# A change to a kernel

A Trainium2 kernel in Tile for eight cores. Each change is traced through the code before it is run; then its result is given, and at the end why.

## The inputs

From the reference program:

~~~python
kernel_name = 'mk_seq_preln_d1_jaxref_r8_926a77'
~~~

The reference program's inputs, by name, type and shape, before any split over the cores:

~~~text
L0_attn_hidden_states: bfloat16 [8, 512, 256]
L0_attn_wq: bfloat16 [256, 256]
L0_attn_wk: bfloat16 [256, 256]
L0_attn_wv: bfloat16 [256, 256]
L0_attn_wo: bfloat16 [256, 256]
L0_attn_rel_pos: bfloat16 [127, 8]
L0_ffn_w_gate_up: bfloat16 [2048, 256]
L0_ffn_w_proj: bfloat16 [256, 1024]
~~~

## The kernel

This version passes the check below.

~~~python
import math
import numpy as np
import ml_dtypes
import concourse.bass as bass
import concourse.tile as tile
from concourse import mybir
F32 = mybir.dt.float32
BF16 = mybir.dt.bfloat16
ALU = mybir.AluOpType
ACT = mybir.ActivationFunctionType
AX = mybir.AxisListType
ENG = mybir.EngineType
S = 512
D = 256
NH = 32
HD = 8
NJ = 8
SQ8 = math.sqrt(8.0)
KAPPA = 2.4
BAND = 252
ND = 4
NB = 4
GROUP = [list(range(8))]
def input_shard_spec():
    ax = ("core_a", "core_b", "hbm")
    return {
        "L0_attn_hidden_states": (ax, None, None),
        "L0_ffn_w_gate_up": (ax, None),
        "L0_ffn_w_proj": (None, ax),
    }
def _constants():
    q = np.arange(512)
    par = (np.arange(128) // 32) % 2
    kc = np.zeros((128, 512), np.float32)
    sm = np.zeros((16, 642), np.float32)
    for g in range(4):
        kc[32 * g + 8:32 * g + 16] = -2.0
        kc[32 * g + 16:32 * g + 24] = 1.0
        for r in range(2):
            for c in range(4):
                kc[32 * g + 24 + 4 * r + c] = (q // 128) == c
    for kind in range(2):
        for r in range(2):
            for c in range(4):
                p = 8 * kind + 4 * r + c
                for g in range(4):
                    sm[p, 32 * g + 24 + 4 * r + c] = 1.0
                sm[p, 128:640] = (q > c * 128 + 189) if kind == 0 else (q < c * 128 - 62)
                sm[p, 640] = float(r == 1)
                sm[p, 641] = 1.0 if r == 0 else -1.0
    ea = np.zeros((128, 132), np.float32)
    ea[:, 0:128] = np.eye(128)
    ea[:, 128] = np.where((np.arange(128) % 32) // 8 == 1, 0.0, -3e38)
    ea[:, 129] = par == 0
    ea[:, 130] = par == 1
    j = np.arange(380)
    sel = np.zeros((128, 380), np.float32)
    sel[np.clip(252 - j, 0, 126), j] = 1.0
    eb = np.concatenate([sel, np.eye(128)[::-1]], axis=1)
    k2 = np.stack([kc * (par == 0)[:, None], kc * (par == 1)[:, None]], axis=1)
    bf = ml_dtypes.bfloat16
    return sm.astype(bf), ea.astype(bf), eb.astype(bf), kc.astype(bf), k2.astype(bf)
def kernel(tc, ins, outs):
    nc = tc.nc
    V, A, T, G = nc.vector, nc.scalar, nc.tensor, nc.gpsimd
    x_in = ins["L0_attn_hidden_states"]
    out = outs[0]
    sm_np, ea_np, eb_np, kc_np, k2_np = _constants()
    sm_d = nc.inline_tensor(sm_np, name="csm")
    ea_d = nc.inline_tensor(ea_np, name="cea")
    eb_d = nc.inline_tensor(eb_np, name="ceb")
    kc_d = nc.inline_tensor(kc_np, name="ckc")
    k2_d = nc.inline_tensor(k2_np, name="ck2")
    scr_k = nc.dram_tensor("scr_k", [128, S], BF16)
    scr_q = nc.dram_tensor("scr_q", [4, 128, S], BF16)
    brow_d = nc.dram_tensor("brow_scratch", [1, 384], BF16)
    with (
        tc.sbuf_pool(name="persist", bufs=1) as pp,
        tc.sbuf_pool(name="work", bufs=2) as wk,
        tc.sbuf_pool(name="epool", bufs=28) as ep,
        tc.psum_pool(name="ps_s", bufs=2) as ps,
        tc.psum_pool(name="ps_v", bufs=1) as pv,
        tc.psum_pool(name="ps_m", bufs=3) as pm,
        tc.manual_schedule(engines={ENG.PE, ENG.DVE, ENG.Activation, ENG.Pool, ENG.SP}),
    ):
        x = pp.tile([128, 4, D], BF16, name="x")
        wraw = {}
        def load_x(h):
            nc.sync.dma_start(out=x[:, 2 * h:2 * h + 2, :],
                              in_=x_in[0, 256 * h:256 * h + 256, :].rearrange("(t p) d -> p t d", p=128))
        def load_w(n, e):
            wraw[n] = pp.tile([128, 2, D], BF16, name="raw_" + n)
            e.dma_start(out=wraw[n][:], in_=ins["L0_attn_" + n][:, :].rearrange("(c p) d -> p c d", p=128))
        ea = pp.tile([128, 132], BF16, name="ea")
        eb = pp.tile([128, 508], BF16, name="eb")
        kconst = pp.tile([128, S], BF16, name="kconst")
        sm = pp.tile([16, 642], BF16, name="sm")
        rp = pp.tile([127, HD], BF16, name="rp")
        rp16 = pp.tile([16, HD], BF16, name="rp16")
        rpa = ins["L0_attn_rel_pos"][:, :]
        load_w("wk", nc.scalar)
        nc.scalar.dma_start(out=ea[:], in_=ea_d[:, :])
        load_x(0)
        load_w("wq", nc.sync)
        load_x(1)
        nc.sync.dma_start(out=rp16[:], in_=bass.AP(rpa.tensor, 0, [[126 * HD, 2], [0, 8], [1, HD]]))
        nc.sync.dma_start(out=sm[:], in_=sm_d[:, :])
        nc.sync.dma_start(out=kconst[:], in_=kc_d[:, :])
        nc.sync.dma_start(out=rp[:], in_=rpa)
        nc.sync.dma_start(out=eb[:], in_=eb_d[:, :])
        load_w("wv", nc.sync)
        load_w("wo", nc.sync)
        wg = pp.tile([128, 2, D], BF16, name="wg")
        nc.sync.dma_start(out=wg[:], in_=ins["L0_ffn_w_gate_up"][:, :].rearrange("(c p) d -> p c d", p=128))
        wpj = pp.tile([128, 2, 128], BF16, name="wpj")
        nc.sync.dma_start(out=wpj[:], in_=ins["L0_ffn_w_proj"][:, :].rearrange("(c p) d -> p c d", p=128))
        ident = ea[:, 0:128]
        flip = eb[:, 380:508]
        wz = pp.tile([128, 512], BF16, name="wz")
        V.memset(wz[:], 0.0)
        def warm(n, cols=512):
            p = pv.tile([128, 512], F32, name="v")
            for _ in range(n):
                T.matmul(p[:, 0:cols], wz[:, 0:128], wz[:, 0:cols], start=True, stop=True)
        wqT = pp.tile([128, 2, ND, 4, 32], BF16, name="wqT")
        wkT = pp.tile([128, 2, ND, 4, 32], BF16, name="wkT")
        V.memset(wkT[:].bitcast(F32), 0.0)
        V.memset(wqT[:].bitcast(F32), 0.0)
        neghalf = pp.tile([128, 4], F32, name="neghalf")
        G.memset(neghalf[:], -0.5)
        half = pp.tile([128, 2], F32, name="half")
        G.memset(half[:], 0.5)
        erow = pp.tile([1, 384], BF16, name="erow")
        G.memset(erow[:], 0.0)
        vaug = pp.tile([128, 4, NH, 32], BF16, name="vaug")
        ones = pp.tile([128, 1], BF16, name="ones")
        def ln_stats(src, n, pre):
            st = wk.tile([128, n, 6], F32, name=pre + "st")
            mv = wk.tile([128, n, 2], F32, name=pre + "mv")
            ve = wk.tile([128, n], F32, name=pre + "ve")
            for t in range(n):
                V.bn_stats(out=st[:, t, :], in_=src[:, t, :])
            for t in range(n):
                V.bn_aggr(out=mv[:, t, :], in_=st[:, t, :])
            V.tensor_scalar(out=ve[:], in0=mv[:, :, 1], scalar1=1e-5, scalar2=None, op0=ALU.add)
            return mv, ve
        def ln_pow(ve, n, pre):
            rs = wk.tile([128, n], F32, name=pre + "rs")
            G.tensor_tensor(out=rs[:], in0=ve[:], in1=neghalf[:, 0:n], op=ALU.pow)
            return rs
        def ln_norm(src, n, dst, mv, rs):
            for t in range(n):
                V.tensor_scalar(out=dst[:, t, :], in0=src[:, t, :], scalar1=mv[:, t, 0:1],
                                scalar2=rs[:, t:t + 1], op0=ALU.subtract, op1=ALU.mult)
        def wtr(src):
            p = pm.tile([128, 2, D], BF16, name="m")
            for c in range(2):
                for o in range(2):
                    T.transpose(p[:, c, o * 128:(o + 1) * 128], src[:, o, c * 128:(c + 1) * 128], ident)
            return p
        def pad_copy(p, dst, o):
            A.copy(out=dst[:, :, :, :, o:o + 8].rearrange("p c j g d -> p c (j g) d"),
                   in_=p[:, :, 0:32 * ND].rearrange("p c (n d) -> p c n d", d=8))
        warm(6)
        xn = pp.tile([128, 4, D], BF16, name="xn")
        xnT = pp.tile([128, 2, S], BF16, name="xnT")
        sqs = wk.tile([128, 2, D], F32, name="sqs")
        kn = pp.tile([128, 2], F32, name="kn")
        for c in range(2):
            A.activation(out=sqs[:, c, :], in_=wraw["wk"][:, c, :], func=ACT.Square, accum_out=kn[:, c:c + 1])
        mv0, ve0 = ln_stats(x[:, 0:2, :], 2, "a")
        rs0 = ln_pow(ve0, 2, "a")
        G.tensor_tensor(out=kn[:], in0=kn[:], in1=half[:], op=ALU.pow)
        lm = pp.tile([128, 3], F32, name="lm")
        V.tensor_copy(out=lm[:], in_=ea[:, 128:131])
        lim = lm[:, 0:1]
        fr = pp.tile([16, 1], F32, name="fr")
        V.tensor_reduce(out=fr[:], in_=rp16[:], axis=AX.X, op=ALU.add)
        V.tensor_scalar(out=fr[:], in0=fr[:], scalar1=SQ8 / HD, scalar2=None, op0=ALU.mult)
        fh = pp.tile([16, 1], BF16, name="fh")
        V.tensor_copy(out=fh[:], in_=fr[:])
        ln_norm(x[:, 0:2, :], 2, xn[:, 0:2, :], mv0, rs0)
        fb = pp.tile([16, 1], F32, name="fb")
        V.tensor_tensor(out=fb[:], in0=fh[:], in1=sm[:, 641:642], op=ALU.mult)
        wqs = pp.tile([128, 2, D], BF16, name="raw_wqs")
        for c in range(2):
            V.tensor_scalar(out=wqs[:, c, :], in0=wraw["wq"][:, c, :], scalar1=kn[:, c:c + 1], scalar2=KAPPA,
                            op0=ALU.mult, op1=ALU.mult)
        fs = pp.tile([16, 1], F32, name="fs")
        V.scalar_tensor_tensor(out=fs[:], in0=sm[:, 640:641], scalar=fr[:], in1=fb[:], op0=ALU.mult, op1=ALU.add)
        dense = pp.tile([128, 3, 2, 128], BF16, name="dense")
        pwk = wtr(wraw["wk"])
        pad_copy(pwk, wkT, 0)
        pwq = wtr(wraw["wq"])
        pad_copy(pwq, wqT, 0)
        A.copy(out=dense[:, 0], in_=pwk[:, :, 128:256])
        A.copy(out=dense[:, 1], in_=pwq[:, :, 128:256])
        warm(2)
        xp0 = ps.tile([128, 2, 256], BF16, name="s")
        for t in range(2):
            for c in range(2):
                T.transpose(xp0[:, c, t * 128:(t + 1) * 128], xn[:, t, c * 128:(c + 1) * 128], ident)
        V.tensor_copy(out=xnT[:, :, 0:256], in_=xp0[:])
        selT = pp.tile([16, 128], BF16, name="selT")
        V.tensor_scalar(out=selT[:], in0=sm[:, 0:128], scalar1=fs[:], scalar2=None, op0=ALU.mult)
        r = pp.tile([127, 1], F32, name="r")
        V.tensor_reduce(out=r[:], in_=rp[:], axis=AX.X, op=ALU.add)
        st1 = wk.tile([128, 2, 6], F32, name="st1")
        V.bn_stats(out=st1[:, 0, :], in_=x[:, 2, :])
        rh = pp.tile([127, 2], BF16, name="rh")
        V.tensor_copy(out=rh[:, 0:1], in_=r[:])
        warm(1, 256)
        pwqs = wtr(wqs)
        qconst = pp.tile([128, S], BF16, name="qconst")
        pqc = ps.tile([128, S], F32, name="s")
        T.matmul(pqc[:], selT[:], sm[:, 128:640], start=True, stop=True)
        pad_copy(pwqs, wqT, 8)
        pad_copy(pwqs, wqT, 16)
        A.copy(out=qconst[:], in_=pqc[:])
        warm(1, 256)
        G.memset(vaug[:].rearrange("p t h d -> p (t h d)").bitcast(F32), 0.0)
        G.memset(vaug[:, :, :, 8:9], 1.0)
        G.memset(ones[:], 1.0)
        qa = [pp.tile([128, S], BF16, name=f"qa{j}") for j in range(ND)]
        qall = pp.tile([128, NJ - ND, S], BF16, name="qall")
        ka = [pp.tile([128, 2, S], BF16, name=f"ka{j}") for j in range(ND)]
        kd2 = pp.tile([128, 2, NJ - ND, S], BF16, name="kd2")
        qd = pp.tile([128, 4, S], BF16, name="qd")
        def qa_of(j):
            return qa[j] if j < ND else qall[:, j - ND, :]
        def ka_of(j, par):
            return ka[j][:, par, :] if j < ND else kd2[:, par, j - ND, :]
        def proj_mm(j, isq, lo, n):
            w = (wqT if isq else wkT)
            p = pm.tile([128, n], F32, name="m")
            for c in range(2):
                T.matmul(p[:], w[:, c, j, :, :].rearrange("p g d -> p (g d)"), xnT[:, c, lo:lo + n],
                         start=(c == 0), stop=(c == 1))
            return p
        def proj_ev(p, j, isq, lo, n):
            if isq:
                V.scalar_tensor_tensor(out=qa[j][:, lo:lo + n], in0=p[:], scalar=lim, in1=qconst[:, lo:lo + n],
                                       op0=ALU.max, op1=ALU.add)
            else:
                kt = wk.tile([128, n], BF16, name="kt")
                V.tensor_tensor(out=kt[:], in0=p[:], in1=kconst[:, lo:lo + n], op=ALU.add)
                for par in range(2):
                    if j < 2:
                        V.tensor_scalar(out=ka[j][:, par, lo:lo + n], in0=kt[:], scalar1=lm[:, 1 + par:2 + par],
                                        scalar2=None, op0=ALU.mult)
                    else:
                        G.tensor_tensor(out=ka[j][:, par, lo:lo + n], in0=kt[:],
                                        in1=ea[:, 129 + par:130 + par].broadcast_to([128, n]), op=ALU.mult)
        band = pp.tile([128, BAND], BF16, name="band")
        wvT = pp.tile([128, 2, D], BF16, name="wvT")
        woT = pp.tile([128, 2, D], BF16, name="woT")
        ctxn = pp.tile([128, 4, D], BF16, name="ctxn")
        rcs = pp.tile([128, 4, NJ, 4, 1], F32, name="rcs")
        h1 = pp.tile([128, 4, D], F32, name="h1")
        wall = pp.tile([128, 8, 768], BF16, name="wall")
        class Grp:
            pass
        units, glist = [], []
        order = [(0, 256, 0), (256, 256, 0), (0, 256, 1)]
        order += [(128 * b, 128, j) for b in range(NB) for j in range(2 if b < 2 else 1, NJ)]
        for q0, Q, j in order:
            g = Grp()
            g.q0, g.Q, g.j, g.es, g.units = q0, Q, j, {}, []
            g.done = q0 // 128 if j == NJ - 1 else None
            nch = 512 // Q
            for cp in range(4 // nch):
                for gp in range(2):
                    g.units.append(len(units))
                    units.append((g, gp, [cp * nch + k for k in range(nch)]))
            glist.append(g)
        NU = len(units)
        stiles = {}
        def qk(u, dummy=0):
            g, gp, cs = units[u]
            sp = ps.tile([128, 2, len(cs), g.Q], F32, name="s")
            if dummy:
                spf = sp[:].rearrange("p a b q -> p (a b q)")
                T.matmul(spf[:, 0:dummy], wz[:, 0:128], wz[:, 0:dummy], start=True, stop=True)
            for ci, c in enumerate(cs):
                for gg in range(2):
                    T.matmul(sp[:, gg, ci, :], ka_of(g.j, gp)[64 * gg:64 * gg + 64, c * 128:(c + 1) * 128],
                             qa_of(g.j)[64 * gg:64 * gg + 64, g.q0:g.q0 + g.Q], start=True, stop=True,
                             tile_position=(64 * gg, 0))
            stiles[u] = sp
        def expu(u):
            g, gp, cs = units[u]
            e = ep.tile([128, 2, len(cs), g.Q], BF16, name="e")
            A.activation(out=e[:], in_=stiles.pop(u)[:], func=ACT.Exp, scale=1.0 / SQ8)
            for ci, c in enumerate(cs):
                g.es[gp, c] = (e, ci)
        def bandu(u):
            g, gp, cs = units[u]
            e = g.es[gp, cs[0]][0]
            for ci, c in enumerate(cs):
                lo, hi = max(g.q0, c * 128 - 62), min(g.q0 + g.Q, c * 128 + 190)
                if lo < hi:
                    xo = lo - (c * 128 - 62)
                    ee = e[:, :, ci, lo - g.q0:hi - g.q0]
                    eng = G if hi - lo < 100 else V
                    eng.tensor_tensor(out=ee, in0=ee, in1=band[:, None, xo:xo + hi - lo].broadcast_to([128, 2, hi - lo]),
                                      op=ALU.mult)
        def pvc(g, c):
            if c == 0:
                g.po = pv.tile([128, g.Q], F32, name="v")
            for hh in range(4):
                e, ci = g.es[hh % 2, c]
                T.matmul(g.po[32 * hh:32 * hh + 32, :], vaug[:, c, 4 * g.j + hh, :], e[:, hh // 2, ci, :],
                         start=(c == 0), stop=(c == 3), tile_position=(0, 32 * hh))
            if c == 3:
                g.cu = wk.tile([128, g.Q], BF16, name="cu")
                V.tensor_copy(out=g.cu[:], in_=g.po[:])
        def ctx_t(g):
            ntt = g.Q // 128
            g.pt = pm.tile([128, ntt, 4, 32], BF16, name="m")
            for t in range(ntt):
                T.transpose(g.pt[:, t, :, :].rearrange("p g d -> p (g d)"), g.cu[:, t * 128:(t + 1) * 128], ident)
        def ctx_n(g):
            ntt, t0 = g.Q // 128, g.q0 // 128
            rc = rcs[:, t0:t0 + ntt, g.j, :, :]
            V.reciprocal(out=rc, in_=g.pt[:, :, :, 8:9])
            V.tensor_tensor(out=ctxn[:, t0:t0 + ntt, g.j * 32:(g.j + 1) * 32].rearrange("p t (g d) -> p t g d", g=4),
                            in0=g.pt[:, :, :, 0:8], in1=rc.broadcast_to([128, ntt, 4, 8]), op=ALU.mult)
        def scr_rows(t, off):
            return bass.AP(t, off * S, [[32 * S, 16], [S, 8], [1, S]])
        def dense_mm(i):
            p = pm.tile([128, S], F32, name="m")
            for c in range(2):
                T.matmul(p[:], dense[:, i, c, :], xnT[:, c, :], start=(c == 0), stop=(c == 1))
            return p
        def dense_ev(p, i):
            V.tensor_copy(out=qd[:, i, :], in_=p[:])
            if i == 0:
                nc.sync.dma_start(out=scr_k[:, :], in_=qd[:, 0, :])
                for h in range(4):
                    nc.sync.dma_start(out=kd2[32 * h:32 * h + 8, h % 2, :, :],
                                      in_=bass.AP(scr_k, h * 8 * S, [[S, 8], [32 * S, 4], [1, S]]))
                return
            nc.sync.dma_start(out=scr_rows(scr_q, 0 if i == 1 else 16), in_=qd[:, i, :])
            if i == 2:
                V.tensor_scalar(out=qd[:, 3, :], in0=qd[:, 2, :], scalar1=0.0, scalar2=None, op0=ALU.max)
                nc.sync.dma_start(out=scr_rows(scr_q, 8), in_=qd[:, 3, :])
                nc.sync.dma_start(out=qall[:], in_=bass.AP(scr_q, 0, [[S, 128], [128 * S, 4], [1, S]]))
        def qkproj():
            nc.sync.dma_start(out=bass.AP(scr_q, 24 * S, [[S, 8], [32 * S, 16], [1, S]]),
                              in_=qconst[24:32, None, :].broadcast_to([8, 16, S]))
            for par in range(2):
                nc.sync.dma_start(out=kd2[:, par, :, :], in_=bass.AP(k2_d, par * S, [[2 * S, 128], [0, 4], [1, S]]))
            steps = [("d", j, isq) for j in range(1, ND - 1) for isq in (False, True)]
            steps += [("x", 1, 0), ("x", 2, 0), ("x", 0, 0), ("d", ND - 1, False), ("d", ND - 1, True)]
            ev = None
            for kind, a_, b_ in steps + [(None, 0, 0)]:
                if ev:
                    ev()
                if kind == "d":
                    ev = (lambda p, j, q: lambda: proj_ev(p, j, q, 0, 512))(proj_mm(a_, b_, 0, 512), a_, b_)
                elif kind == "x":
                    ev = (lambda p, i: lambda: dense_ev(p, i))(dense_mm(a_), a_)
                yield 1024
        def vproj():
            ev = None
            for t in range(5):
                if ev:
                    A.copy(out=vaug[:, t - 1, :, 0:8], in_=ev[:].rearrange("p (h d) -> p h d", d=8))
                if t < 4:
                    ev = pm.tile([128, D], F32, name="m")
                    for c in range(2):
                        T.matmul(ev[:], xnT[:, c, t * 128:(t + 1) * 128], wvT[:, c, :], start=(c == 0), stop=(c == 1))
                    yield 512
            yield 0
        def ffn_weights():
            q_ = {}
            for nm, src, n in (("g", wg, 512), ("p", wpj, 256)):
                ng = n // 64
                w3 = src[:].rearrange("p c (g e) -> p (c g) e", e=64)
                sm_ = wk.tile([128, ng], F32, name="qsm")
                V.tensor_reduce(out=sm_[:], in_=w3, axis=AX.X, op=ALU.add, apply_absolute_value=True)
                yield 0
                sc = wk.tile([128, ng], BF16, name="qsc")
                V.tensor_scalar(out=sc[:], in0=sm_[:], scalar1=1.0 / 64, scalar2=None, op0=ALU.mult)
                V.tensor_scalar(out=sc[:], in0=sc[:], scalar1=1e-8, scalar2=None, op0=ALU.max)
                hp = wk.tile([128, ng], F32, name="qhp")
                V.tensor_scalar(out=hp[:], in0=sc[:], scalar1=0.5, scalar2=None, op0=ALU.mult)
                hn = wk.tile([128, ng], F32, name="qhn")
                V.tensor_scalar(out=hn[:], in0=sc[:], scalar1=-0.5, scalar2=None, op0=ALU.mult)
                yield 0
                ma = wk.tile([128, ng, 64], BF16, name="qma")
                mb = wk.tile([128, ng, 64], BF16, name="qmb")
                bc = lambda t: t[:].rearrange("p (g o) -> p g o", o=1).broadcast_to([128, ng, 64])
                V.tensor_tensor(out=ma[:], in0=w3, in1=bc(hp), op=ALU.is_gt)
                yield 0
                V.tensor_tensor(out=mb[:], in0=w3, in1=bc(hn), op=ALU.is_lt)
                yield 0
                G.tensor_tensor(out=ma[:], in0=ma[:], in1=mb[:], op=ALU.subtract)
                yield 0
                G.tensor_tensor(out=ma[:], in0=ma[:], in1=bc(sc), op=ALU.mult)
                yield 0
                G.tensor_tensor(out=mb[:], in0=ma[:], in1=w3, op=ALU.subtract)
                yield 0
                wq = wk.tile([128, ng, 64], BF16, name="qw" + nm)
                G.tensor_tensor(out=wq[:], in0=w3, in1=mb[:], op=ALU.add)
                yield 0
                q_[nm] = wq[:].rearrange("p g e -> p (g e)")
            yield 0
            yield 0
            pk = pp.tile([128, 768], BF16, name="pk")
            p = pm.tile([128, 768], BF16, name="m")
            for c in range(2):
                for o in range(2):
                    T.transpose(p[:, c * 256 + o * 128:c * 256 + (o + 1) * 128],
                                q_["g"][:, o * 256 + c * 128:o * 256 + (c + 1) * 128], ident)
            for o in range(2):
                T.transpose(p[:, 512 + o * 128:512 + (o + 1) * 128], q_["p"][:, o * 128:(o + 1) * 128], ident)
            yield 768
            V.tensor_copy(out=pk[:], in_=p[:])
            with tc.collective(replica_groups=GROUP, shared_outs=[wall[:]], sems=1) as cc:
                (recv,) = cc.sems
                inc = cc.remote_dma_broadcast_einops(wall[:], pk[:], remote_sem=recv, repeat="R p f -> S p R f")
                cc.wait_inc(recv, inc, acquire=[wall[:]])
            yield 0
            p = wtr(wraw["wo"])
            yield 512
            V.tensor_copy(out=woT[:], in_=p[:])
            yield 0
        def post(b):
            last = b == NB - 1
            cT = wk.tile([128, 2, 128], BF16, name="cT")
            p = pm.tile([128, 2, 128], BF16, name="m")
            for c in range(2):
                T.transpose(p[:, c, :], ctxn[:, b, c * 128:(c + 1) * 128], ident)
            yield 256
            V.tensor_copy(out=cT[:], in_=p[:])
            yield 0
            ao = pm.tile([128, D], F32, name="m")
            for c in range(2):
                T.matmul(ao[:], cT[:, c, :], woT[:, c, :], start=(c == 0), stop=(c == 1))
            yield 512
            hh = h1[:, b:b + 1, :]
            V.tensor_tensor(out=h1[:, b, :], in0=ao[:], in1=x[:, b, :], op=ALU.add)
            mv, ve = ln_stats(hh, 1, "b")
            rs = ln_pow(ve, 1, "b")
            yield 0
            yield 0
            hn = wk.tile([128, 1, D], BF16, name="hn")
            ln_norm(hh, 1, hn, mv, rs)
            yield 0
            hnT = wk.tile([128, 2, 128], BF16, name="hnT")
            p = pm.tile([128, 2, 128], BF16, name="m")
            for c in range(2):
                T.transpose(p[:, c, :], hn[:, 0, c * 128:(c + 1) * 128], ident)
            yield 256
            V.tensor_copy(out=hnT[:], in_=p[:])
            yield 0
            hT = wk.tile([128, 8, 128], BF16, name="hT")
            hs = wk.tile([128, 8, 128], BF16, name="hs")
            def act(i, gu):
                a = wk.tile([128, 2, 128], F32, name="aa")
                if last:
                    A.activation(out=a[:], in_=gu[:, :, 0, :], func=ACT.Silu)
                else:
                    th = wk.tile([128, 2, 128], F32, name="th")
                    A.activation(out=th[:], in_=gu[:, :, 0, :], func=ACT.Tanh, scale=0.5)
                    V.scalar_tensor_tensor(out=a[:], in0=th[:], scalar=1.0, in1=gu[:, :, 0, :], op0=ALU.add, op1=ALU.mult)
                h2 = hT[:, 2 * i:2 * i + 2, :]
                V.tensor_tensor(out=h2, in0=a[:], in1=gu[:, :, 1, :], op=ALU.mult)
                if last:
                    A.activation(out=hs[:, 2 * i:2 * i + 2, :], in_=h2, func=ACT.Square)
                else:
                    G.tensor_tensor(out=hs[:, 2 * i:2 * i + 2, :], in0=h2, in1=h2, op=ALU.mult)
            prev = None
            for i in range(5):
                if i < 4:
                    gu = pm.tile([128, 2, 2, 128], F32, name="m")
                    for k in range(2):
                        for u in range(2):
                            for c in range(2):
                                T.matmul(gu[:, k, u, :], wall[:, u * 4 + i, c * 256 + k * 128:c * 256 + k * 128 + 128],
                                         hnT[:, c, :], start=(c == 0), stop=(c == 1))
                if i:
                    act(i - 1, prev)
                prev = gu
                if i < 4:
                    yield 1024
            yield 0
            ss = pm.tile([128, 1], F32, name="m")
            yp = pm.tile([128, D], F32, name="m")
            for i in range(8):
                T.matmul(yp[:], hT[:, i, :], wall[:, i, 512:768], start=(i == 0), stop=(i == 7))
                if i == 3:
                    yield 1024
            for i in range(8):
                T.matmul(ss[:], hs[:, i, :], ones[:], start=(i == 0), stop=(i == 7))
            yield 1024
            ms = wk.tile([128, 1], F32, name="ms")
            V.tensor_scalar(out=ms[:], in0=ss[:], scalar1=1.0 / 1024,
                            scalar2=(1 if last else 4) * 1.1920929e-07, op0=ALU.mult, op1=ALU.add)
            rs = wk.tile([128, 1], F32, name="rs2")
            G.tensor_tensor(out=rs[:], in0=ms[:], in1=neghalf[:, 0:1], op=ALU.pow)
            yield 0
            res = pp.tile([128, D], BF16, name=f"res{b}")
            V.scalar_tensor_tensor(out=res[:], in0=yp[:], scalar=rs[:], in1=h1[:, b, :], op0=ALU.mult, op1=ALU.add)
            ga = pp.tile([128, 8, D], BF16, name=f"ga{b}")
            with tc.collective(replica_groups=GROUP, shared_outs=[ga[:]], sems=1) as cc:
                (recv,) = cc.sems
                inc = cc.remote_dma_broadcast_einops(ga[:], res[:], remote_sem=recv, repeat="R p f -> S p R f")
                cc.wait_inc(recv, inc, acquire=[ga[:]])
            nc.sync.dma_start(out=out[:, b * 128:(b + 1) * 128, :].rearrange("r p d -> p r d"), in_=ga[:])
            yield 0
        pk0 = proj_mm(0, False, 0, 256)
        proj_ev(pk0, 0, False, 0, 256)
        A.copy(out=dense[:, 2], in_=pwqs[:, :, 128:256])
        warm(2, 256)
        pq0 = proj_mm(0, True, 0, 256)
        V.tensor_tensor(out=rh[:, 1:2], in0=r[:], in1=rh[:, 0:1], op=ALU.subtract)
        V.bn_stats(out=st1[:, 1, :], in_=x[:, 3, :])
        mv1 = wk.tile([128, 2, 2], F32, name="mv1")
        for t in range(2):
            V.bn_aggr(out=mv1[:, t, :], in_=st1[:, t, :])
        ve1 = wk.tile([128, 2], F32, name="ve1")
        V.tensor_scalar(out=ve1[:], in0=mv1[:, :, 1], scalar1=1e-5, scalar2=None, op0=ALU.add)
        proj_ev(pq0, 0, True, 0, 256)
        rs1 = ln_pow(ve1, 2, "c")
        rrow = pm.tile([1, 380], F32, name="m")
        for i in range(2):
            T.matmul(rrow[:], rh[:, i:i + 1], eb[0:127, 0:380], start=(i == 0), stop=(i == 1))
        A.activation(out=erow[:, 0:380], in_=rrow[:], func=ACT.Exp, scale=1.0 / HD)
        nc.sync.dma_start(out=brow_d[:, :], in_=erow[:])
        bandr = pp.tile([128, BAND], BF16, name="bandr")
        nc.sync.dma_start(out=bandr[:], in_=bass.AP(brow_d, 0, [[1, 128], [1, BAND]]))
        warm(2, 256)
        qk(0)
        qk(1)
        ln_norm(x[:, 2:4, :], 2, xn[:, 2:4, :], mv1, rs1)
        pwv = wtr(wraw["wv"])
        xp1 = pm.tile([128, 2, 256], BF16, name="m")
        for t in range(2):
            for c in range(2):
                T.transpose(xp1[:, c, t * 128:(t + 1) * 128], xn[:, 2 + t, c * 128:(c + 1) * 128], ident)
        V.tensor_copy(out=xnT[:, :, 256:512], in_=xp1[:])
        pk1 = proj_mm(0, False, 256, 256)
        proj_ev(pk1, 0, False, 256, 256)
        pq1 = proj_mm(0, True, 256, 256)
        V.tensor_copy(out=wvT[:], in_=pwv[:])
        proj_ev(pq1, 0, True, 256, 256)
        def band_b():
            bandp = pm.tile([128, BAND], F32, name="m")
            T.matmul(bandp[:], flip, bandr[:], start=True, stop=True)
            V.tensor_copy(out=band[:], in_=bandp[:])
        def pull(gens):
            n = 0
            while gens:
                try:
                    n += next(gens[0])
                    return n
                except StopIteration:
                    gens.pop(0)
            return n
        fa, fb_, posts = [qkproj()], [], []
        sched = {}
        def at(u, fn):
            sched.setdefault(u, []).append(fn)
        def finish_group(u, g):
            pvc(g, 3)
            at(u + 1, lambda: ctx_t(g))
            at(u + 2, lambda: ctx_n(g))
            if g.done is not None:
                at(u + 3, lambda: posts.append(post(g.done)))
        steps = []
        for g in glist:
            if g.Q == 256:
                steps.append((g.units[1], lambda u, g=g: (pvc(g, 0), pvc(g, 1))))
                steps.append((g.units[3], lambda u, g=g: (pvc(g, 2), finish_group(u, g))))
            else:
                steps.append((g.units[1], lambda u, g=g: (pvc(g, 0), pvc(g, 1), pvc(g, 2), finish_group(u, g))))
        banded = {}
        bq = u = acc = 0
        BSTART = 4
        VREADY = 9
        lastpv = -1
        while u < NU or steps or any(k >= u for k in sched):
            cols = 0
            if u < NU:
                expu(u)
            if u == NU - 1:
                dum = wk.tile([128, 1], F32, name="dum")
                A.activation(out=dum[:], in_=neghalf[:, 0:1], func=ACT.Silu)
            if u == BSTART:
                band_b()
            quota = 0 if u < BSTART else (1 if u < 8 else 2)
            while quota and bq < min(u, NU):
                bandu(bq)
                banded[bq] = u
                bq += 1
                quota -= 1
            did_pv = False
            if steps and u >= VREADY and banded.get(steps[0][0], u) <= u - 2 and (lastpv < u - 1 or len(steps) * 2 > NU - u):
                steps.pop(0)[1](u)
                did_pv = True
                lastpv = u
            for fn in sched.pop(u, []):
                fn()
            cols += pull(fa)
            if u < 3:
                cols += pull(fa)
            if u == 3:
                fb_ += [vproj(), ffn_weights()]
            cols += pull(fb_)
            cols += pull(posts)
            if not did_pv:
                cols += pull(posts)
            acc = min(acc - 150 + cols, 400)
            if u + 2 < NU:
                d = 0
                if acc < -200:
                    d = min(512, -acc // 64 * 64)
                    acc += d
                qk(u + 2, d)
            u += 1
        while fa or fb_ or posts:
            pull(fa)
            pull(fb_)
            pull(posts)
~~~

## The check

Each version is built for the chip and then run in the instruction-level simulator with its race detector on. The run must end, and the outputs must be finite and agree with the reference within bounds. A version can fail by a data race, a semaphore race, a deadlock, NaN or inf, wrong values, a read of memory that it has not written, or a refusal by the build. The simulator fills memory that was never written with NaN and refuses most reads of bytes that still belong to an earlier tile. Tile gives a tile its slot at its first write; tiles of one tag take their slots in the order in which the code first writes them, while other ready work may be reordered; a deadlock over slots is found when the kernel is built.

## Change 1, to the kernel above

~~~diff
--- before.py
+++ after.py
@@ -206,9 +206,15 @@
         r = pp.tile([127, 1], F32, name="r")
         V.tensor_reduce(out=r[:], in_=rp[:], axis=AX.X, op=ALU.add)
         st1 = wk.tile([128, 2, 6], F32, name="st1")
-        V.bn_stats(out=st1[:, 0, :], in_=x[:, 2, :])
+        for t in range(2):
+            V.bn_stats(out=st1[:, t, :], in_=x[:, 2 + t, :])
+        mv1 = wk.tile([128, 2, 2], F32, name="mv1")
+        for t in range(2):
+            V.bn_aggr(out=mv1[:, t, :], in_=st1[:, t, :])
         rh = pp.tile([127, 2], BF16, name="rh")
         V.tensor_copy(out=rh[:, 0:1], in_=r[:])
+        ve1 = wk.tile([128, 2], F32, name="ve1")
+        V.tensor_scalar(out=ve1[:], in0=mv1[:, :, 1], scalar1=1e-5, scalar2=None, op0=ALU.add)
         warm(1, 256)
         pwqs = wtr(wqs)
         qconst = pp.tile([128, S], BF16, name="qconst")
@@ -219,6 +225,7 @@
         A.copy(out=qconst[:], in_=pqc[:])
         warm(1, 256)
         G.memset(vaug[:].rearrange("p t h d -> p (t h d)").bitcast(F32), 0.0)
+        rs1 = ln_pow(ve1, 2, "c")
         G.memset(vaug[:, :, :, 8:9], 1.0)
         G.memset(ones[:], 1.0)
         qa = [pp.tile([128, S], BF16, name=f"qa{j}") for j in range(ND)]
@@ -239,18 +246,9 @@
             return p
         def proj_ev(p, j, isq, lo, n):
             if isq:
-                V.scalar_tensor_tensor(out=qa[j][:, lo:lo + n], in0=p[:], scalar=lim, in1=qconst[:, lo:lo + n],
-                                       op0=ALU.max, op1=ALU.add)
+                q_ev(p, j, lo, n)
             else:
-                kt = wk.tile([128, n], BF16, name="kt")
-                V.tensor_tensor(out=kt[:], in0=p[:], in1=kconst[:, lo:lo + n], op=ALU.add)
-                for par in range(2):
-                    if j < 2:
-                        V.tensor_scalar(out=ka[j][:, par, lo:lo + n], in0=kt[:], scalar1=lm[:, 1 + par:2 + par],
-                                        scalar2=None, op0=ALU.mult)
-                    else:
-                        G.tensor_tensor(out=ka[j][:, par, lo:lo + n], in0=kt[:],
-                                        in1=ea[:, 129 + par:130 + par].broadcast_to([128, n]), op=ALU.mult)
+                k_masks(k_ev(p, j, lo, n), j, lo, n)
         band = pp.tile([128, BAND], BF16, name="band")
         wvT = pp.tile([128, 2, D], BF16, name="wvT")
         woT = pp.tile([128, 2, D], BF16, name="woT")
@@ -301,7 +299,7 @@
                 if lo < hi:
                     xo = lo - (c * 128 - 62)
                     ee = e[:, :, ci, lo - g.q0:hi - g.q0]
-                    eng = G if hi - lo < 100 else V
+                    eng = G if hi - lo < 100 and u >= 26 and (u + c) % 2 == 0 else V
                     eng.tensor_tensor(out=ee, in0=ee, in1=band[:, None, xo:xo + hi - lo].broadcast_to([128, 2, hi - lo]),
                                       op=ALU.mult)
         def pvc(g, c):
@@ -365,7 +363,7 @@
             ev = None
             for t in range(5):
                 if ev:
-                    A.copy(out=vaug[:, t - 1, :, 0:8], in_=ev[:].rearrange("p (h d) -> p h d", d=8))
+                    V.tensor_copy(out=vaug[:, t - 1, :, 0:8], in_=ev[:].rearrange("p (h d) -> p h d", d=8))
                 if t < 4:
                     ev = pm.tile([128, D], F32, name="m")
                     for c in range(2):
@@ -405,6 +403,9 @@
                 G.tensor_tensor(out=wq[:], in0=w3, in1=mb[:], op=ALU.add)
                 yield 0
                 q_[nm] = wq[:].rearrange("p g e -> p (g e)")
+            p = wtr(wraw["wo"])
+            yield 512
+            V.tensor_copy(out=woT[:], in_=p[:])
             yield 0
             yield 0
             pk = pp.tile([128, 768], BF16, name="pk")
@@ -422,22 +423,22 @@
                 inc = cc.remote_dma_broadcast_einops(wall[:], pk[:], remote_sem=recv, repeat="R p f -> S p R f")
                 cc.wait_inc(recv, inc, acquire=[wall[:]])
             yield 0
-            p = wtr(wraw["wo"])
-            yield 512
-            V.tensor_copy(out=woT[:], in_=p[:])
-            yield 0
         def post(b):
             last = b == NB - 1
             cT = wk.tile([128, 2, 128], BF16, name="cT")
             p = pm.tile([128, 2, 128], BF16, name="m")
             for c in range(2):
                 T.transpose(p[:, c, :], ctxn[:, b, c * 128:(c + 1) * 128], ident)
+            if last:
+                warm(1)
             yield 256
             V.tensor_copy(out=cT[:], in_=p[:])
             yield 0
             ao = pm.tile([128, D], F32, name="m")
             for c in range(2):
                 T.matmul(ao[:], cT[:, c, :], woT[:, c, :], start=(c == 0), stop=(c == 1))
+            if last:
+                warm(5)
             yield 512
             hh = h1[:, b:b + 1, :]
             V.tensor_tensor(out=h1[:, b, :], in0=ao[:], in1=x[:, b, :], op=ALU.add)
@@ -452,6 +453,8 @@
             p = pm.tile([128, 2, 128], BF16, name="m")
             for c in range(2):
                 T.transpose(p[:, c, :], hn[:, 0, c * 128:(c + 1) * 128], ident)
+            if last:
+                warm(1)
             yield 256
             V.tensor_copy(out=hnT[:], in_=p[:])
             yield 0
@@ -467,14 +470,12 @@
                     V.scalar_tensor_tensor(out=a[:], in0=th[:], scalar=1.0, in1=gu[:, :, 0, :], op0=ALU.add, op1=ALU.mult)
                 h2 = hT[:, 2 * i:2 * i + 2, :]
                 V.tensor_tensor(out=h2, in0=a[:], in1=gu[:, :, 1, :], op=ALU.mult)
-                if last:
-                    A.activation(out=hs[:, 2 * i:2 * i + 2, :], in_=h2, func=ACT.Square)
-                else:
+                if not last:
                     G.tensor_tensor(out=hs[:, 2 * i:2 * i + 2, :], in0=h2, in1=h2, op=ALU.mult)
             prev = None
             for i in range(5):
                 if i < 4:
-                    gu = pm.tile([128, 2, 2, 128], F32, name="m")
+                    gu = (ps if last and i > 1 else pm).tile([128, 2, 2, 128], F32, name="s" if last and i > 1 else "m")
                     for k in range(2):
                         for u in range(2):
                             for c in range(2):
@@ -486,6 +487,9 @@
                 if i < 4:
                     yield 1024
             yield 0
+            if last:
+                for i in range(4):
+                    A.activation(out=hs[:, 2 * i:2 * i + 2, :], in_=hT[:, 2 * i:2 * i + 2, :], func=ACT.Square)
             ss = pm.tile([128, 1], F32, name="m")
             yp = pm.tile([128, D], F32, name="m")
             for i in range(8):
@@ -510,20 +514,38 @@
                 cc.wait_inc(recv, inc, acquire=[ga[:]])
             nc.sync.dma_start(out=out[:, b * 128:(b + 1) * 128, :].rearrange("r p d -> p r d"), in_=ga[:])
             yield 0
+        def k_masks(kt, j, lo, n):
+            for par in range(2):
+                if j < 2:
+                    V.tensor_scalar(out=ka[j][:, par, lo:lo + n], in0=kt[:], scalar1=lm[:, 1 + par:2 + par],
+                                    scalar2=None, op0=ALU.mult)
+                else:
+                    G.tensor_tensor(out=ka[j][:, par, lo:lo + n], in0=kt[:],
+                                    in1=ea[:, 129 + par:130 + par].broadcast_to([128, n]), op=ALU.mult)
+        def k_ev(p, j, lo, n):
+            kt = wk.tile([128, n], BF16, name="kt")
+            V.tensor_tensor(out=kt[:], in0=p[:], in1=kconst[:, lo:lo + n], op=ALU.add)
+            return kt
+        def q_ev(p, j, lo, n):
+            V.scalar_tensor_tensor(out=qa[j][:, lo:lo + n], in0=p[:], scalar=lim, in1=qconst[:, lo:lo + n],
+                                   op0=ALU.max, op1=ALU.add)
         pk0 = proj_mm(0, False, 0, 256)
-        proj_ev(pk0, 0, False, 0, 256)
+        kt0 = k_ev(pk0, 0, 0, 256)
         A.copy(out=dense[:, 2], in_=pwqs[:, :, 128:256])
         warm(2, 256)
         pq0 = proj_mm(0, True, 0, 256)
+        q_ev(pq0, 0, 0, 256)
+        k_masks(kt0, 0, 0, 256)
         V.tensor_tensor(out=rh[:, 1:2], in0=r[:], in1=rh[:, 0:1], op=ALU.subtract)
-        V.bn_stats(out=st1[:, 1, :], in_=x[:, 3, :])
-        mv1 = wk.tile([128, 2, 2], F32, name="mv1")
+        ln_norm(x[:, 2:4, :], 2, xn[:, 2:4, :], mv1, rs1)
+        warm(3, 256)
+        qk(0)
+        qk(1)
+        xp1 = pm.tile([128, 2, 256], BF16, name="m")
         for t in range(2):
-            V.bn_aggr(out=mv1[:, t, :], in_=st1[:, t, :])
-        ve1 = wk.tile([128, 2], F32, name="ve1")
-        V.tensor_scalar(out=ve1[:], in0=mv1[:, :, 1], scalar1=1e-5, scalar2=None, op0=ALU.add)
-        proj_ev(pq0, 0, True, 0, 256)
-        rs1 = ln_pow(ve1, 2, "c")
+            for c in range(2):
+                T.transpose(xp1[:, c, t * 128:(t + 1) * 128], xn[:, 2 + t, c * 128:(c + 1) * 128], ident)
+        V.tensor_copy(out=xnT[:, :, 256:512], in_=xp1[:])
         rrow = pm.tile([1, 380], F32, name="m")
         for i in range(2):
             T.matmul(rrow[:], rh[:, i:i + 1], eb[0:127, 0:380], start=(i == 0), stop=(i == 1))
@@ -531,21 +553,14 @@
         nc.sync.dma_start(out=brow_d[:, :], in_=erow[:])
         bandr = pp.tile([128, BAND], BF16, name="bandr")
         nc.sync.dma_start(out=bandr[:], in_=bass.AP(brow_d, 0, [[1, 128], [1, BAND]]))
-        warm(2, 256)
-        qk(0)
-        qk(1)
-        ln_norm(x[:, 2:4, :], 2, xn[:, 2:4, :], mv1, rs1)
-        pwv = wtr(wraw["wv"])
-        xp1 = pm.tile([128, 2, 256], BF16, name="m")
-        for t in range(2):
-            for c in range(2):
-                T.transpose(xp1[:, c, t * 128:(t + 1) * 128], xn[:, 2 + t, c * 128:(c + 1) * 128], ident)
-        V.tensor_copy(out=xnT[:, :, 256:512], in_=xp1[:])
         pk1 = proj_mm(0, False, 256, 256)
-        proj_ev(pk1, 0, False, 256, 256)
+        kt1 = k_ev(pk1, 0, 256, 256)
         pq1 = proj_mm(0, True, 256, 256)
-        V.tensor_copy(out=wvT[:], in_=pwv[:])
-        proj_ev(pq1, 0, True, 256, 256)
+        k_masks(kt1, 0, 256, 256)
+        q_ev(pq1, 0, 256, 256)
+        def wv_t():
+            pwv = wtr(wraw["wv"])
+            V.tensor_copy(out=wvT[:], in_=pwv[:])
         def band_b():
             bandp = pm.tile([128, BAND], F32, name="m")
             T.matmul(bandp[:], flip, bandr[:], start=True, stop=True)
@@ -566,9 +581,7 @@
         def finish_group(u, g):
             pvc(g, 3)
             at(u + 1, lambda: ctx_t(g))
-            at(u + 2, lambda: ctx_n(g))
-            if g.done is not None:
-                at(u + 3, lambda: posts.append(post(g.done)))
+            at(u + 2, lambda: (ctx_n(g), g.done is not None and posts.append(post(g.done))))
         steps = []
         for g in glist:
             if g.Q == 256:
@@ -597,23 +610,27 @@
                 bq += 1
                 quota -= 1
             did_pv = False
-            if steps and u >= VREADY and banded.get(steps[0][0], u) <= u - 2 and (lastpv < u - 1 or len(steps) * 2 > NU - u):
+            if steps and u >= VREADY and banded.get(steps[0][0], u) <= u - (2 if u < NU else 0) and (lastpv < u - 1 or len(steps) * 2 > NU - u):
                 steps.pop(0)[1](u)
                 did_pv = True
                 lastpv = u
             for fn in sched.pop(u, []):
                 fn()
+            if u < 3:
+                qk(u + 2)
             cols += pull(fa)
-            if u < 3:
-                cols += pull(fa)
-            if u == 3:
+            if u == 2:
+                wv_t()
+            if u == 4:
                 fb_ += [vproj(), ffn_weights()]
             cols += pull(fb_)
+            if u >= 16:
+                cols += pull(fb_)
             cols += pull(posts)
             if not did_pv:
                 cols += pull(posts)
             acc = min(acc - 150 + cols, 400)
-            if u + 2 < NU:
+            if 3 <= u and u + 2 < NU:
                 d = 0
                 if acc < -200:
                     d = min(512, -acc // 64 * 64)
~~~

### Trace

1. The hunks, in order.
- Prologue: `bn_stats` for x tile 3 and `bn_aggr` for x tiles 2 and 3 (`mv1`, `ve1`, work pool) move up. `rs1 = ln_pow(ve1, 2, "c")` goes between the Pool memsets of `vaug`.
- `proj_ev` is split into `q_ev`, `k_ev` and `k_masks`, defined further down.
- `bandu`: Pool is chosen for fewer tiles.
- `vproj`: the `vaug` copy goes from ScalarE to VectorE.
- `ffn_weights`: the `wo` transpose (tag "m") moves ahead of `pk`.
- `post`: the last block gets `warm` (tag "v"), `gu` for i>1 in tag "s", and `hs` squares after the loop.
- Prologue tail: `qk(0)`, `qk(1)`, `xp1`, `rrow` and the k/q evictions are reordered; `wv_t` is deferred.
- Driver: `qk(u+2)` early for u<3, one `fa` pull per u, `wv_t` at u=2, `fb_` from u=4 and doubled from u=16, `post` appended one step earlier, and a looser tail condition.

2. Is each new name bound before use? `proj_ev` looks up `q_ev` and `k_masks` when called. Its remaining callers are the lambdas of `qkproj`, first run from the driver, after `def k_masks`, `def k_ev` and `def q_ev` have executed. `mv1` and `rs1` are assigned before `ln_norm(x[:, 2:4, :], 2, xn[:, 2:4, :], mv1, rs1)`. The pow reads `neghalf`, memset earlier, and `ve1`, written earlier on VectorE. All operands are SBUF, so Pool may take them. Closed.

3. Prologue data. `qk(0)` and `qk(1)` are units of group (0,256,j=0) with cs=[0,1]. They read `ka[0]` columns 0–255, written by `k_masks(kt0, 0, 0, 256)`, and `qa[0]` columns 0–255, written by `q_ev(pq0, 0, 0, 256)`. Both lines stand before `qk(0)`. `xp1` reads `xn` tiles 2 and 3, normalised just above. `pk1` reads `xnT[:, c, 256:512]`, copied before it. `kt0` and `kt1` fit the two "kt" slots.

4. Does the early `qk(u + 2)` outrun its data? At u=0 it issues unit 2, cs=[2,3], needing `ka[0]` columns 256–511: `k_masks(kt1, 0, 256, 256)` precedes the loop. Units 4–7 need `qa[0]` 256–511, also written there. The later branch has `3 <= u`, so no unit is issued twice. Two "s" tiles stay live: `expu(0)` pops unit 0 before `qk(2)` takes the freed slot. It holds.

5. One `fa` pull per trip slows the projections. Pull k evicts step k-1. For j=1 the q eviction is at u=2, while unit 8, the first j=1 unit, is issued at u=6. For j=2 the eviction is at u=4 and unit 12 is issued at u=10. The dense evictions with their DMAs fall at u=5, 6 and 7, and unit 16 (j=4) comes at u=14. For j=3 the last eviction is at u=9 and unit 14 comes at u=12. Every write precedes its reader in program order.

6. `vproj` now starts at u=4. It writes `vaug` tiles 0 to 3 at u=5, 6, 7 and 8. `VREADY = 9`, so the first `pvc` is one trip later. `wvT` comes from `wv_t` at u=2, before the first `vproj` matmul. VectorE may read PSUM, and the copy lands over the Pool memset traced before it. Closed by `if steps and u >= VREADY`.

7. Could tag "m" (three slots) deadlock? The test is whether four tiles are ever live between first write and last read in code order.
- Prologue: `pwk`, `pwq` and `pwqs` make at most three. `pwqs` is last read by the `dense[:, 2]` copy, after `pk0`, by which point `pwk` and `pwq` are finished.
- u=2: one `fa` tile plus `pwv`. u=4: one `fa` tile plus `bandp`, before `fb_` starts. u=5 to 8: one `fa` tile and one `vproj` tile.
- `ffn_weights` has its first pull at u=9, its 7th at u=15 and two per trip afterwards. Pull 17 (u=20) transposes `wo`, pull 18 (u=21) copies it. Pulls 20 and 21, for `pk` and the wall collective, are both at u=22. With one `pt` that is two live.

8. When does the first `post` start? NU is 12+12+12+14+14 = 64, with 32 steps. Step s from 6 on waits for unit 2s+1, banded at 2s+2, so it runs at u=2s+4. Block 0 ends with step 11 at u=26, and `post(0)` is appended at u=28. The `fb_` work ended by u=23, so `woT` and `wall` are written and waited for, and no `fb_` tile overlaps. A `post` holds at most two "m" tiles (`gu` with `prev`, or `yp` with `ss`) and `pt` adds one: three. In `sched`, `ctx_n` of the older group was queued before `ctx_t` of the newer, so `pt` never doubles. No cycle.

9. The append sits in the same lambda as `ctx_n`, which is evaluated first in the tuple, so `ctxn` is written before `post` transposes it. `g.done is not None` keeps block 0 valid.

10. Tail: step 29 at u=62. Step 30 (unit 61 banded at 62) at u=64 and step 31 (unit 63 banded at 64) at u=65, where `len(steps) * 2 > NU - u` is 2 > -1. Banding precedes the step inside a trip. At u=66 `ctx_n` of step 30 precedes `ctx_t` of step 31, and `post(3)` is appended at u=67. The two "cu" slots suffice.

11. `warm` in the last `post` takes the single "v" slot. Would an open `g.po` hold it? `post(3)` exists only after the last group's `cu` copy at u=65, and no later `pvc` exists. The warm tile has no reader to wait for.

12. `gu` in "s" for i=2 and 3: [128,2,2,128] fp32 is 2048 bytes, one bank in a 4096-byte slot. All score tiles have been popped by `expu(63)`, and two slots serve two tiles. The Trainium skill's PSUM page says the first matmul of a group clears bits over the whole bank. The four (k,u) groups run one after another, so none is cut open; the data of finished groups stays.

13. `hs` in the last block: `act(3, prev)` at i=4 finishes `hT`, then four Squares fill all eight columns of `hs` before the `ss` matmuls read them. Nothing is left unwritten.

14. `bandu` only changes engine. Both work on SBUF, and every edge on `e` is generated from the accesses. The e tiles in flight peak near ten of 28. Step 8's sums need no SBUF growth, since every work tile existed already. The collectives keep their order on each core.

15. Weighing: no fault was found. The riskiest new access is the last block's `gu` in the score slots together with `warm` in the single "v" slot. Both are closed by `post(3)` being appended only after the last `ctx_n`. The slower projections are closed by the counts of step 5. The forecast is a pass; the remaining doubt is a slot or ordering detail in the reordered prologue.

Verdict before the run: it passes the check (chance of passing: 89 in 100).

### Result

The version passed the check.

## Why change 1 passed

A near version read memory that it had not written, or went out of bounds:

~~~text
concourse.bass_interp.WorkerFailure: Worker process crashed during simulation: 1 (exit code 1), 2 (exit code 1), 3 (exit code 1), 4 (exit code 1), 5 (exit code 1), 6 (exit code 1), 7 (exit code 1), 8 (exit code 1)
Worker 1 raised RuntimeError: Attempt to read data for sbuf tensor woT_266 (id: 63) accessed memory that's uninitialized
(The other workers' errors are in this exception's `raised`, and on stderr.)
~~~

From that version to this one:

~~~diff
--- before.py
+++ after.py
@@ -404,4 +404,7 @@
                 yield 0
                 q_[nm] = wq[:].rearrange("p g e -> p (g e)")
+            p = wtr(wraw["wo"])
+            yield 512
+            V.tensor_copy(out=woT[:], in_=p[:])
             yield 0
             yield 0
@@ -420,8 +423,4 @@
                 inc = cc.remote_dma_broadcast_einops(wall[:], pk[:], remote_sem=recv, repeat="R p f -> S p R f")
                 cc.wait_inc(recv, inc, acquire=[wall[:]])
-            yield 0
-            p = wtr(wraw["wo"])
-            yield 512
-            V.tensor_copy(out=woT[:], in_=p[:])
             yield 0
         def post(b):
@@ -626,4 +625,6 @@
                 fb_ += [vproj(), ffn_weights()]
             cols += pull(fb_)
+            if u >= 16:
+                cols += pull(fb_)
             cols += pull(posts)
             if not did_pv:
~~~

The place where the near version broke is the first use of `woT` in `post(0)`. Step 11 runs at u=26, so `ctx_n` and the append of `post(0)` fall at u=28. That trip has a `pvc` step, so it gives one pull. Trip 29 gives two pulls, and the second reaches `T.matmul(ao[:], cT[:, c, :], woT[:, c, :], ...)`.

In the near version `fb_` was pulled once per trip, and the `wo` block stood after the wall collective. `ffn_weights` begins at u=9, so the collective was its 20th pull (u=28), `wtr(wraw["wo"])` the 21st (u=29), and `V.tensor_copy(out=woT[:], in_=p[:])` the 22nd (u=30). The read at u=29 thus preceded the write in program order. This fits the message, which names `woT_266` as uninitialized; that matmul is the only line that reads `woT`.

Here the copy is the 18th pull, and `if u >= 16:` doubles the pulls, so it is issued at u=21. By the same count, either edit alone would put it before u=29 (u=26 or u=23; not run).

The rule comes from the code and the message: the generators' pull order sets program order, and a read placed ahead of a buffer's first write finds it uninitialized.

On a chip. No chip run of this version is shown, and a pass in the simulator leaves that open.

The trace in hindsight. The forecast was right. Step 8 decided it: `post(0)` is appended at u=28 while "The `fb_` work ended by u=23", and step 7 puts the `woT` copy at pull 18, u=21. Recounting 16 quantisation pulls from u=9, doubled from u=16, gives the same numbers. The projection trips of step 5, the tail of step 10 and the 2048-byte `gu` of step 12 also recount correctly. The closing paragraph ranked `gu` and `warm` as the riskiest accesses; the near version broke instead at the order that step 8 counts, which has a margin of eight trips here (u=21 against u=29). The pass settles the doubt over slots in the reordered prologue, since a deadlock over slots is found when the kernel is built; the doubt over ordering it settles for the simulator only.

To carry over. When generators pulled by a driver loop are delayed, or their consumer is started earlier, count pulls to the trip that writes each buffer and the trip that first reads it, including trips that pull twice.
